# A change to a kernel

A Trainium2 kernel in Tile for eight cores. Each change is traced through the code before it is run; then its result is given, and at the end why.

## The inputs

From the reference program:

~~~python
kernel_name = 'mk_decoder_preln_d1_seqx_r4_3567b8'
~~~

The reference program's inputs, by name, type and shape, before any split over the cores:

~~~text
x: bfloat16 [64, 256, 256]
ctx_1024: bfloat16 [64, 120, 256]
L0_attn_W: bfloat16 [768, 256]
L0_attn_b: bfloat16 [768]
L0_xattn_Wq: bfloat16 [256, 256]
L0_xattn_Wkv: bfloat16 [32, 256]
L0_xattn_Wc: bfloat16 [256, 256]
L0_ffn_W_router: bfloat16 [256, 4]
L0_ffn_W1: bfloat16 [4, 256, 1024]
L0_ffn_b1: bfloat16 [4, 1024]
L0_ffn_Wo: bfloat16 [1024, 256]
L0_ffn_bo: bfloat16 [256]
L0_ffn_ln_gamma: bfloat16 [256]
L0_ffn_ln_beta: bfloat16 [256]
~~~

## The kernel

This version passes the check below. Lines that stand in the diff are not repeated here, as marked.

~~~python
from concourse import bass, mybir
from concourse.masks import make_identity
from concourse.kernels.custom_comms.mesh import tile_mesh_allgather_device
BF = mybir.dt.bfloat16
F32 = mybir.dt.float32
ALU = mybir.AluOpType
ACTF = mybir.ActivationFunctionType
AX = mybir.AxisListType
GROUPS = [list(range(8))]
NB = 8
M = 120
SCALE = 0.25
NEG = -1.0e30
def input_shard_spec():
# ... lines 15 to 115 stand in the diff
        for k in range(2):
            nc.tensor.transpose(pt[:, k, j * 128:(j + 1) * 128], src[:, j, k * 128:(k + 1) * 128], c.ident[:])
# ... lines 118 to 143 stand in the diff
            for k in range(2):
                o = which * 256 + m * 128
# ... lines 146 to 156 stand in the diff
    for s in range(2):
# ... lines 158 to 209 stand in the diff
        nc.tensor.transpose(pt[:, k, :], ctx[:, k * 128:(k + 1) * 128], c.ident[0:M, 0:M])
    kvT = wk.tile([128, 2, M], BF, tag="kvT", name="kvT")
    nc.vector.tensor_copy(out=kvT[:], in_=pt[:])
    mk = wk.tile([128, 2, M], BF, tag="mk", name="mk")
    pm = ps.tile([128, 2, M], F32, tag="mm", name="mk_ps")
    for eo in range(2):
        for k in range(2):
            nc.tensor.matmul(pm[:, eo, :], lhsT=c.wkeo[:, k, eo, :, :].rearrange("p g d -> p (g d)"), rhs=kvT[:, k, :],
                             start=(k == 0), stop=(k == 1))
    nc.vector.tensor_copy(out=mk[:], in_=pm[:])
    vx = wk.tile([M, 17], F32, tag="vx", name="vx")
    nc.gpsimd.memset(vx[:, 16:17], 1.0)
    pm2 = ps.tile([M, 16], F32, tag="mm", name="mv_ps")
    for k in range(2):
# ... lines 224 to 241 stand in the diff
            nc.tensor.matmul(sc[:, j, :], lhsT=qT[:, k, j * 128:(j + 1) * 128], rhs=kvT[:, k, :],
                             start=(k == 0), stop=(k == 1))
    mx = wk.tile([128, 2, 1], F32, tag="xmx", name="xmx")
    nc.vector.reduce_max(out=mx[:], in_=sc[:], axis=AX.X)
    oh = wk.tile([128, 2, M], BF, tag="xoh", name="xoh")
# ... lines 247 to 300 stand in the diff
        for k in range(2):
# ... lines 302 to 311 stand in the diff
            nc.tensor.matmul(lg[:, j, :], lhsT=xnT[:, k, j * 128:(j + 1) * 128], rhs=c.wr[:, k, :],
                             start=(k == 0), stop=(k == 1))
    mx = wk.tile([128, 2, 1], F32, tag="rmx", name="rmx")
    nc.vector.reduce_max(out=mx[:], in_=lg[:], axis=AX.X)
    eq = wk.tile([128, 2, 4], F32, tag="req", name="req")
# ... lines 317 to 324 stand in the diff
    for j in range(2):
        nc.tensor.transpose(pt[:, j * 128:(j + 1) * 128], ohb[:, j, :], c.ident[:])
    ohT = wk.tile([4, 256], BF, tag="ohT", name="ohT")
    nc.vector.tensor_copy(out=ohT[:], in_=pt[:])
    xmT = wk.tile([128, 4, 2, 256], BF, tag="xmT", name="xmT")
    for j in range(2):
        xm = wk.tile([128, 4, 256], BF, tag="xm", name="xm")
        for e in range(4):
            nc.vector.tensor_scalar(out=xm[:, e, :], in0=xn[:, j, :], scalar1=oh[:, j, e:e + 1], scalar2=None,
                                    op0=ALU.mult)
        pt = ps.tile([128, 8, 128], BF, tag="mm", name="xm_ps")
        for e in range(4):
            for k in range(2):
# ... lines 338 to 343 stand in the diff
        for ii in range(2):
            i = i2 * 2 + ii
            for e in range(4):
                for k in range(2):
                    nc.tensor.matmul(ph[:, ii, :], lhsT=c.w1[:, e, k, i * 128:(i + 1) * 128], rhs=xmT[:, e, k, :],
# ... lines 349 to 370 stand in the diff
    pid = nc.partition_id()
# ... lines 372 to 399 stand in the diff
~~~

## The check

Each version is built for the chip and then run in the instruction-level simulator with its race detector on. The run must end, and the outputs must be finite and agree with the reference within bounds. A version can fail by a data race, a semaphore race, a deadlock, NaN or inf, wrong values, a read of memory that it has not written, or a refusal by the build. The simulator fills memory that was never written with NaN and refuses most reads of bytes that still belong to an earlier tile. Tile gives a tile its slot at its first write; tiles of one tag take their slots in the order in which the code first writes them, while other ready work may be reordered; a deadlock over slots is found when the kernel is built.

## Change 1, to the kernel above

~~~diff
--- before.py
+++ after.py
@@ -15,101 +15,103 @@
     return {}
 class Consts:
     pass
-def load_consts(tc, nc, ins, cp, wp, ps):
+def load_consts(tc, nc, ins, cp, wp):
     c = Consts()
-    ident = cp.tile([128, 128], BF, name="ident")
-    make_identity(nc, ident[:])
-    c.ident = ident
-    w_raw = wp.tile([128, 6, 256], BF, name="w_raw")
-    nc.scalar.dma_start(out=w_raw[:], in_=ins["L0_attn_W"][:, :].rearrange("(i p) c -> p i c", p=128))
-    wq_raw = wp.tile([128, 2, 256], BF, name="wq_raw")
-    nc.scalar.dma_start(out=wq_raw[:], in_=ins["L0_xattn_Wq"][:, :].rearrange("(i p) c -> p i c", p=128))
-    wc_raw = wp.tile([128, 2, 256], BF, name="wc_raw")
-    nc.scalar.dma_start(out=wc_raw[:], in_=ins["L0_xattn_Wc"][:, :].rearrange("(i p) c -> p i c", p=128))
-    wkv_raw = wp.tile([32, 256], BF, name="wkv_raw")
-    nc.scalar.dma_start(out=wkv_raw[:], in_=ins["L0_xattn_Wkv"][:, :])
+    c.w_raw = wp.tile([128, 6, 256], BF, name="w_raw")
+    nc.scalar.dma_start(out=c.w_raw[:], in_=ins["L0_attn_W"][:, :].rearrange("(i p) c -> p i c", p=128))
+    brow = wp.tile([1, 512], BF, name="brow")
+    nc.scalar.dma_start(out=brow[:, 0:256], in_=ins["L0_attn_b"][0:256].unsqueeze(0))
+    nc.scalar.dma_start(out=brow[:, 256:512], in_=ins["L0_attn_b"][512:768].unsqueeze(0))
+    c.brow = brow
+    c.wq_raw = wp.tile([128, 2, 256], BF, name="wq_raw")
+    nc.scalar.dma_start(out=c.wq_raw[:], in_=ins["L0_xattn_Wq"][:, :].rearrange("(i p) c -> p i c", p=128))
+    c.wkv_raw = wp.tile([32, 256], BF, name="wkv_raw")
+    nc.scalar.dma_start(out=c.wkv_raw[:], in_=ins["L0_xattn_Wkv"][:, :])
+    c.wc_raw = wp.tile([128, 2, 256], BF, name="wc_raw")
+    nc.scalar.dma_start(out=c.wc_raw[:], in_=ins["L0_xattn_Wc"][:, :].rearrange("(i p) c -> p i c", p=128))
+    c.wr = cp.tile([128, 2, 4], BF, name="wr")
+    c.rows = wp.tile([1, 2, 256], BF, name="rows")
+    c.bo = cp.tile([1, 256], BF, name="bo")
     c.w1 = cp.tile([128, 4, 2, 1024], BF, name="w1")
-    nc.scalar.dma_start(out=c.w1[:], in_=ins["L0_ffn_W1"][:, :, :].rearrange("e (k p) i -> p e k i", p=128))
     c.wo = cp.tile([128, 8, 256], BF, name="wo")
-    nc.scalar.dma_start(out=c.wo[:], in_=ins["L0_ffn_Wo"][:, :].rearrange("(i p) o -> p i o", p=128))
     c.b1 = cp.tile([4, 1024], BF, name="b1")
-    nc.scalar.dma_start(out=c.b1[:], in_=ins["L0_ffn_b1"][:, :])
-    c.wr = cp.tile([128, 2, 4], BF, name="wr")
-    nc.scalar.dma_start(out=c.wr[:], in_=ins["L0_ffn_W_router"][:, :].rearrange("(k p) e -> p k e", p=128))
-    c.bv = cp.tile([1, 256], BF, name="bv")
-    nc.scalar.dma_start(out=c.bv[:], in_=ins["L0_attn_b"][512:768].unsqueeze(0))
-    bq_raw = wp.tile([128, 2], BF, name="bq_raw")
-    nc.scalar.dma_start(out=bq_raw[:], in_=ins["L0_attn_b"][0:256].rearrange("(i p) -> p i", p=128))
-    rows = wp.tile([1, 2, 256], BF, name="rows")
-    nc.scalar.dma_start(out=rows[:, 0, :], in_=ins["L0_ffn_ln_gamma"][:].unsqueeze(0))
-    nc.scalar.dma_start(out=rows[:, 1, :], in_=ins["L0_ffn_ln_beta"][:].unsqueeze(0))
-    c.bo = cp.tile([1, 256], BF, name="bo")
-    nc.scalar.dma_start(out=c.bo[:], in_=ins["L0_ffn_bo"][:].unsqueeze(0))
+    c.ident = cp.tile([128, 128], BF, name="ident")
+    make_identity(nc, c.ident[:])
     c.ones = cp.tile([128, 256], BF, name="ones")
     nc.vector.memset(c.ones[:], 1.0)
-    c.bq = cp.tile([128, 2], F32, name="bq")
-    nc.vector.tensor_copy(out=c.bq[:], in_=bq_raw[:])
-    def transposed(dst, src, n):
-        for i in range(n):
-            pt = ps.tile([128, 2, 128], BF, tag="mm", name="wt_ps")
-            for k in range(2):
-                nc.tensor.transpose(pt[:, k, :], src[:, i, k * 128:(k + 1) * 128], ident[:])
-            nc.vector.tensor_copy(out=dst[:, :, i * 128:(i + 1) * 128], in_=pt[:])
+    c.prio = cp.tile([128, 2, 4], F32, name="prio")
+    for e in range(4):
+        nc.gpsimd.memset(c.prio[:, :, e:e + 1], float(4 - e))
+    c.mhalf = cp.tile([128, 2], F32, name="mhalf")
+    nc.gpsimd.memset(c.mhalf[:], -0.5)
+    c.eps = cp.tile([128, 2], F32, name="eps")
+    nc.gpsimd.memset(c.eps[:, 0:1], 1e-5)
+    nc.gpsimd.memset(c.eps[:, 1:2], 0.0)
+    c.wkeo = cp.tile([128, 2, 2, 4, 32], BF, name="wkeo")
+    nc.gpsimd.memset(c.wkeo[:], 0.0)
+    return c
+def load_late(nc, ins, c):
+    nc.sync.dma_start(out=c.wr[:], in_=ins["L0_ffn_W_router"][:, :].rearrange("(k p) e -> p k e", p=128))
+    nc.sync.dma_start(out=c.rows[:, 0, :], in_=ins["L0_ffn_ln_gamma"][:].unsqueeze(0))
+    nc.sync.dma_start(out=c.rows[:, 1, :], in_=ins["L0_ffn_ln_beta"][:].unsqueeze(0))
+    nc.sync.dma_start(out=c.bo[:], in_=ins["L0_ffn_bo"][:].unsqueeze(0))
+    nc.sync.dma_start(out=c.b1[:], in_=ins["L0_ffn_b1"][:, :])
+    nc.sync.dma_start(out=c.w1[:], in_=ins["L0_ffn_W1"][:, :, :].rearrange("e (k p) i -> p e k i", p=128))
+    nc.sync.dma_start(out=c.wo[:], in_=ins["L0_ffn_Wo"][:, :].rearrange("(i p) o -> p i o", p=128))
+def transposed_weight(nc, ps, c, dst, src, n):
+    for i in range(n):
+        pt = ps.tile([128, 2, 128], BF, tag="mm", name="wt_ps")
+        for k in range(2):
+            nc.tensor.transpose(pt[:, k, :], src[:, i, k * 128:(k + 1) * 128], c.ident[:])
+        nc.vector.tensor_copy(out=dst[:, :, i * 128:(i + 1) * 128], in_=pt[:])
+def prep_attn_weights(nc, cp, ps, c):
     c.wT = cp.tile([128, 2, 768], BF, name="wT")
-    transposed(c.wT, w_raw, 6)
+    transposed_weight(nc, ps, c, c.wT, c.w_raw, 6)
+    c.bqv = cp.tile([128, 2], F32, name="bqv")
+    pt = ps.tile([128, 2, 1], F32, tag="mm", name="bq_ps")
+    for i in range(2):
+        nc.tensor.matmul(pt[:, i, :], lhsT=c.brow[:, i * 128:(i + 1) * 128], rhs=c.ones[0:1, 0:1], start=True, stop=True)
+    nc.vector.tensor_copy(out=c.bqv[:], in_=pt[:, :, 0])
+def prep_xattn_weights(nc, cp, ps, c):
     c.wqT = cp.tile([128, 2, 256], BF, name="wqT")
-    transposed(c.wqT, wq_raw, 2)
+    transposed_weight(nc, ps, c, c.wqT, c.wq_raw, 2)
     c.wcT = cp.tile([128, 2, 256], BF, name="wcT")
-    transposed(c.wcT, wc_raw, 2)
+    transposed_weight(nc, ps, c, c.wcT, c.wc_raw, 2)
     c.wkvT = cp.tile([128, 2, 32], BF, name="wkvT")
     pt = ps.tile([128, 2, 32], BF, tag="mm", name="wkvt_ps")
     for k in range(2):
-        nc.tensor.transpose(pt[:, k, :], wkv_raw[:, k * 128:(k + 1) * 128], ident[0:32, 0:32])
+        nc.tensor.transpose(pt[:, k, :], c.wkv_raw[:, k * 128:(k + 1) * 128], c.ident[0:32, 0:32])
     nc.vector.tensor_copy(out=c.wkvT[:], in_=pt[:])
-    c.wkeo = cp.tile([128, 2, 2, 4, 32], BF, name="wkeo")
-    nc.vector.memset(c.wkeo[:], 0.0)
     for k in range(2):
-        for g in range(4):
-            nc.vector.tensor_copy(out=c.wkeo[:, k, 0, g, 0:16], in_=c.wkvT[:, k, 0:16])
-            nc.vector.tensor_copy(out=c.wkeo[:, k, 1, g, 16:32], in_=c.wkvT[:, k, 0:16])
+        src = c.wkvT[:, k, 0:16].unsqueeze(1).to_broadcast([128, 4, 16])
+        nc.gpsimd.tensor_copy(out=c.wkeo[:, k, 0, :, 0:16], in_=src)
+        nc.gpsimd.tensor_copy(out=c.wkeo[:, k, 1, :, 16:32], in_=src)
+def prep_late(nc, cp, ps, c):
     c.gb = cp.tile([128, 2, 256], F32, name="gb")
     gps = ps.tile([128, 2, 256], F32, tag="mm", name="gb_ps")
-    nc.tensor.matmul(gps[:], lhsT=c.ones[0:1, 0:128], rhs=rows[:], start=True, stop=True)
+    nc.tensor.matmul(gps[:], lhsT=c.ones[0:1, 0:128], rhs=c.rows[:], start=True, stop=True)
     nc.vector.tensor_copy(out=c.gb[:], in_=gps[:])
-    pidx = wp.tile([128, 1], mybir.dt.int32, name="pidx")
-    nc.gpsimd.iota(pidx[:], pattern=[[0, 1]], base=0, channel_multiplier=1)
-    podd = wp.tile([128, 1], mybir.dt.int32, name="podd")
-    nc.vector.tensor_single_scalar(podd[:], pidx[:], 16, op=ALU.bitwise_and)
-    c.mo = cp.tile([128, 1], F32, name="mo")
-    nc.vector.tensor_scalar(out=c.mo[:], in0=podd[:], scalar1=1.0 / 16, scalar2=None, op0=ALU.mult)
-    c.me = cp.tile([128, 1], F32, name="me")
-    nc.vector.tensor_scalar(out=c.me[:], in0=podd[:], scalar1=-1.0 / 16, scalar2=1.0, op0=ALU.mult, op1=ALU.add)
-    c.tri = cp.tile([128, 2, 128], BF, name="tri")
-    nc.vector.memset(c.tri[:], 1.0)
-    nc.gpsimd.affine_select(out=c.tri[:], in_=c.tri[:], pattern=[[0, 2], [1, 128]], compare_op=ALU.is_ge,
-                            fill=0.0, base=0, channel_multiplier=-1)
-    c.triadd = cp.tile([128, 128], F32, name="triadd")
-    nc.gpsimd.memset(c.triadd[:], 0.0)
-    nc.gpsimd.affine_select(out=c.triadd[:], in_=c.triadd[:], pattern=[[-1, 128]], compare_op=ALU.is_ge,
-                            fill=NEG, base=0, channel_multiplier=1)
-    c.mhalf = cp.tile([128, 2], F32, name="mhalf")
-    nc.gpsimd.memset(c.mhalf[:], -0.5)
-    c.prio = cp.tile([128, 2, 4], F32, name="prio")
-    for e in range(4):
-        nc.gpsimd.memset(c.prio[:, :, e:e + 1], float(4 - e))
-    return c
-def layer_norm(nc, wk, c, x, out, eps, tag):
-    st = wk.tile([128, 2, 6], F32, tag="ln_st", name="ln_st")
-    mv = wk.tile([128, 2, 2], F32, tag="ln_mv", name="ln_mv")
+def ln_stats(nc, wk, x, tag):
+    st = wk.tile([128, 2, 6], F32, tag=tag + "st", name="ln_st")
+    mv = wk.tile([128, 2, 2], F32, tag=tag + "mv", name="ln_mv")
     for j in range(2):
         nc.vector.bn_stats(out=st[:, j, :], in_=x[:, j, :])
         nc.vector.bn_aggr(out=mv[:, j, :], in_=st[:, j, :])
-    rs = wk.tile([128, 2], F32, tag="ln_rs", name="ln_rs")
-    nc.gpsimd.tensor_scalar(out=rs[:], in0=mv[:, :, 1], scalar1=eps, scalar2=None, op0=ALU.add)
-    nc.gpsimd.tensor_tensor(out=rs[:], in0=rs[:], in1=c.mhalf[:], op=ALU.pow)
-    for j in range(2):
-        nc.vector.tensor_scalar(out=out[:, j, :], in0=x[:, j, :], scalar1=mv[:, j, 0:1], scalar2=rs[:, j:j + 1],
-                                op0=ALU.subtract, op1=ALU.mult)
+    return mv
+def rstd_act(nc, wk, c, mv, tag):
+    r = wk.tile([128, 2], F32, tag=tag + "rs", name="rs")
+    nc.scalar.activation(out=r[:], in_=mv[:, :, 1], func=ACTF.Ln, bias=c.eps[:, 0:1])
+    nc.scalar.activation(out=r[:], in_=r[:], func=ACTF.Exp, scale=-0.5)
+    return r
+def rstd_pool(nc, wk, c, mv, eps, tag):
+    r = wk.tile([128, 2], F32, tag=tag + "rs", name="rs")
+    nc.gpsimd.tensor_scalar(out=r[:], in0=mv[:, :, 1], scalar1=eps, scalar2=None, op0=ALU.add)
+    nc.gpsimd.tensor_tensor(out=r[:], in0=r[:], in1=c.mhalf[:], op=ALU.pow)
+    return r
+def ln_apply(eng, x, mv, r, out):
+    for j in range(2):
+        eng.tensor_scalar(out=out[:, j, :], in0=x[:, j, :], scalar1=mv[:, j, 0:1], scalar2=r[:, j:j + 1],
+                          op0=ALU.subtract, op1=ALU.mult)
 def transpose_tokens(nc, wk, ps, c, src, tag):
     pt = ps.tile([128, 2, 256], BF, tag="mm", name="tt_ps")
     for j in range(2):
@@ -118,26 +120,21 @@
     dst = wk.tile([128, 2, 256], BF, tag=tag, name=tag)
     nc.vector.tensor_copy(out=dst[:], in_=pt[:])
     return dst
-def normalize_heads(nc, wk, pv, out):
-    r = wk.tile([128, 16, 1], F32, tag="nh_r", name="nh_r")
-    nc.vector.reciprocal(out=r[:], in_=pv[:, :, 16:17])
-    nc.vector.tensor_tensor(out=out.rearrange("p (h d) -> p h d", h=16), in0=pv[:, :, 0:16],
-                            in1=r[:].to_broadcast([128, 16, 16]), op=ALU.mult)
-def softmax_rows(nc, wk, ps, c, s_ps, n, tag):
-    mx = wk.tile([128, 1], F32, tag="sm_mx", name="sm_mx")
-    nc.vector.reduce_max(out=mx[:], in_=s_ps[:, 0:n], axis=AX.X)
-    nb = wk.tile([128, 1], F32, tag="sm_nb", name="sm_nb")
-    nc.vector.tensor_scalar(out=nb[:], in0=mx[:], scalar1=-SCALE, scalar2=None, op0=ALU.mult)
-    p = wk.tile([128, 256], BF, tag="sm_p", name="sm_p")
-    nc.scalar.activation(out=p[:, 0:n], in_=s_ps[:, 0:n], func=ACTF.Exp, bias=nb[:], scale=SCALE)
-    return p
-def self_attn(nc, wk, ps, c, x, x1, true_max):
-    xn = wk.tile([128, 2, 256], BF, tag="xn", name="xn")
-    layer_norm(nc, wk, c, x, xn, 1e-5, "a")
-    xnT = transpose_tokens(nc, wk, ps, c, xn, "xnT")
-    qT = wk.tile([128, 2, 256], BF, tag="qT", name="qT")
-    kE = wk.tile([128, 2, 256], BF, tag="kE", name="kE")
-    kO = wk.tile([128, 2, 256], BF, tag="kO", name="kO")
+def normalize_half(nc, wk, pv, out):
+    r = wk.tile([128, 2, 8, 1], F32, tag="nh_r", name="nh_r")
+    nc.vector.reciprocal(out=r[:], in_=pv[:, :, :, 16:17])
+    nc.vector.tensor_tensor(out=out.rearrange("p j (h d) -> p j h d", h=8), in0=pv[:, :, :, 0:16],
+                            in1=r[:].to_broadcast([128, 2, 8, 16]), op=ALU.mult)
+def stage_a(nc, wk, ps, c, x, x1):
+    mv = ln_stats(nc, wk, x, "a")
+    r = rstd_act(nc, wk, c, mv, "a")
+    xn = wk.tile([128, 2, 256], BF, tag="xna", name="xna")
+    ln_apply(nc.vector, x, mv, r, xn)
+    yield
+    xnT = transpose_tokens(nc, wk, ps, c, xn, "xnTa")
+    yield
+    qk = wk.tile([128, 2, 2, 256], BF, tag="qk", name="qk")
+    qkS = wk.tile([128, 2, 2, 256], BF, tag="qkS", name="qkS")
     for which in range(2):
         pq = ps.tile([128, 2, 256], F32, tag="mm", name="pq")
         for m in range(2):
@@ -146,11 +143,13 @@
                 nc.tensor.matmul(pq[:, m, :], lhsT=c.wT[:, k, o:o + 128], rhs=xnT[:, k, :],
                                  start=(k == 0), stop=(k == 1))
         if which == 0:
-            nc.vector.tensor_tensor(out=qT[:], in0=pq[:], in1=c.bq[:].unsqueeze(2).to_broadcast([128, 2, 256]),
+            nc.vector.tensor_tensor(out=qk[:, 0, :, :], in0=pq[:], in1=c.bqv[:].unsqueeze(2).to_broadcast([128, 2, 256]),
                                     op=ALU.add)
         else:
-            nc.vector.tensor_scalar(out=kE[:], in0=pq[:], scalar1=c.me[:], scalar2=None, op0=ALU.mult)
-            nc.vector.tensor_scalar(out=kO[:], in0=pq[:], scalar1=c.mo[:], scalar2=None, op0=ALU.mult)
+            nc.vector.tensor_copy(out=qk[:, 1, :, :], in_=pq[:])
+    for g in range(4):
+        nc.sync.dma_start(out=qkS[32 * g:32 * g + 16, :, :, :], in_=qk[32 * g + 16:32 * g + 32, :, :, :])
+    yield
     v = wk.tile([128, 2, 16, 17], BF, tag="v", name="v")
     nc.gpsimd.memset(v[:, :, :, 16:17], 1.0)
     pvv = ps.tile([128, 2, 256], F32, tag="mm", name="pvv")
@@ -158,52 +157,36 @@
         for k in range(2):
             nc.tensor.matmul(pvv[:, s, :], lhsT=xnT[:, k, s * 128:(s + 1) * 128], rhs=c.wT[:, k, 512:768],
                              start=(k == 0), stop=False)
-        nc.tensor.matmul(pvv[:, s, :], lhsT=c.ones[0:1, 0:128], rhs=c.bv[:], start=False, stop=True)
+        nc.tensor.matmul(pvv[:, s, :], lhsT=c.ones[0:1, 0:128], rhs=c.brow[:, 256:512], start=False, stop=True)
     nc.vector.tensor_copy(out=v[:, :, :, 0:16], in_=pvv[:].rearrange("p s (h d) -> p s h d", h=16))
-    pv = [ps.tile([128, 16, 17], F32, tag="pv", name=f"pv{j}") for j in range(2)]
-    for hp in range(8):
-        m, g = hp // 4, hp % 4
-        rows = slice(32 * g, 32 * g + 32)
-        pT = wk.tile([128, 2, 3, 128], BF, tag="pT", name="pT")
-        if not true_max:
+    yield
+    for m in range(2):
+        pv = ps.tile([128, 2, 8, 17], F32, tag="pv", name="pva")
+        for g in range(4):
+            rows = slice(32 * g, 32 * g + 16)
+            pT = wk.tile([128, 2, 3, 128], BF, tag="pT", name="pT")
             sp = ps.tile([128, 2, 512], F32, tag="S", name="sp")
             for eo in range(2):
-                kk = kE if eo == 0 else kO
-                nc.tensor.matmul(sp[:, eo, 0:128], lhsT=kk[rows, m, 128:256], rhs=qT[rows, m, 128:256],
+                src = qk if eo == 0 else qkS
+                nc.tensor.matmul(sp[:, eo, 0:128], lhsT=src[rows, 1, m, 128:256], rhs=src[rows, 0, m, 128:256],
                                  start=True, stop=True)
-                nc.tensor.matmul(sp[:, eo, 128:384], lhsT=kk[rows, m, 0:128], rhs=qT[rows, m, 0:256],
+                nc.tensor.matmul(sp[:, eo, 128:384], lhsT=src[rows, 1, m, 0:128], rhs=src[rows, 0, m, 0:256],
                                  start=True, stop=True)
             nc.scalar.activation(out=pT[:].rearrange("p h b t -> p h (b t)"), in_=sp[:, :, 0:384],
                                  func=ACTF.Exp, scale=SCALE)
+            nc.gpsimd.affine_select(out=pT[:, :, 0:2, :], in_=pT[:, :, 0:2, :], pattern=[[0, 2], [0, 2], [1, 128]],
+                                    compare_op=ALU.is_ge, fill=0.0, base=0, channel_multiplier=-1)
             for eo in range(2):
-                nc.gpsimd.tensor_tensor(out=pT[:, eo, 0:2, :], in0=pT[:, eo, 0:2, :], in1=c.tri[:], op=ALU.mult)
-        else:
-            for eo in range(2):
-                kk = kE if eo == 0 else kO
-                for j in range(2):
-                    n = 128 * (j + 1)
-                    sp = ps.tile([128, 512], F32, tag="S", name="spt")
-                    nc.tensor.matmul(sp[:, 0:n], lhsT=qT[rows, m, j * 128:(j + 1) * 128], rhs=kk[rows, m, 0:n],
-                                     start=True, stop=True)
-                    nc.vector.tensor_tensor(out=sp[:, n - 128:n], in0=sp[:, n - 128:n], in1=c.triadd[:], op=ALU.add)
-                    p = softmax_rows(nc, wk, ps, c, sp, n, "a")
-                    pt = ps.tile([128, 2, 128], BF, tag="mm", name="pt_ps")
-                    for s in range(j + 1):
-                        nc.tensor.transpose(pt[:, s, :], p[:, s * 128:(s + 1) * 128], c.ident[:])
-                    if j == 0:
-                        nc.vector.tensor_copy(out=pT[:, eo, 1, :], in_=pt[:, 0, :])
-                    else:
-                        nc.vector.tensor_copy(out=pT[:, eo, 2, :], in_=pt[:, 0, :])
-                        nc.vector.tensor_copy(out=pT[:, eo, 0, :], in_=pt[:, 1, :])
-        for eo in range(2):
-            h = hp * 2 + eo
-            nc.tensor.matmul(pv[0][:, h, :], lhsT=pT[:, eo, 1, :], rhs=v[:, 0, h, :], start=True, stop=True)
-            nc.tensor.matmul(pv[1][:, h, :], lhsT=pT[:, eo, 2, :], rhs=v[:, 0, h, :], start=True, stop=False)
-            nc.tensor.matmul(pv[1][:, h, :], lhsT=pT[:, eo, 0, :], rhs=v[:, 1, h, :], start=False, stop=True)
-    for j in range(2):
-        at = wk.tile([128, 256], F32, tag="at", name="at")
-        normalize_heads(nc, wk, pv[j], at[:])
-        nc.gpsimd.tensor_tensor(out=x1[:, j, :], in0=at[:], in1=x[:, j, :], op=ALU.add)
+                h, hl = m * 8 + g * 2 + eo, g * 2 + eo
+                nc.tensor.matmul(pv[:, 0, hl, :], lhsT=pT[:, eo, 1, :], rhs=v[:, 0, h, :], start=True, stop=True)
+                nc.tensor.matmul(pv[:, 1, hl, :], lhsT=pT[:, eo, 2, :], rhs=v[:, 0, h, :], start=True, stop=False)
+                nc.tensor.matmul(pv[:, 1, hl, :], lhsT=pT[:, eo, 0, :], rhs=v[:, 1, h, :], start=False, stop=True)
+            yield
+        at = wk.tile([128, 2, 128], F32, tag="at", name="at")
+        normalize_half(nc, wk, pv, at[:])
+        cs = slice(m * 128, m * 128 + 128)
+        nc.gpsimd.tensor_tensor(out=x1[:, :, cs], in0=at[:], in1=x[:, :, cs], op=ALU.add)
+        yield
 def ctx_prep(nc, wk, ps, c, ctx):
     pt = ps.tile([128, 2, M], BF, tag="mm", name="ct_ps")
     for k in range(2):
@@ -224,18 +207,23 @@
         nc.tensor.matmul(pm2[:], lhsT=kvT[:, k, :], rhs=c.wkvT[:, k, 16:32], start=(k == 0), stop=(k == 1))
     nc.vector.tensor_copy(out=vx[:, 0:16], in_=pm2[:])
     return kvT, mk, vx
-def cross_attn(nc, wk, ps, c, x1, x2, prep, true_max):
-    kvT, mk, vx = prep
-    xn = wk.tile([128, 2, 256], BF, tag="xn", name="xn2")
-    layer_norm(nc, wk, c, x1, xn, 1e-5, "b")
-    xnT = transpose_tokens(nc, wk, ps, c, xn, "xnT")
+def stage_b(nc, wk, ps, c, ctx, x1, x2):
+    kvT, mk, vx = ctx_prep(nc, wk, ps, c, ctx)
+    yield
+    mv = ln_stats(nc, wk, x1, "b")
+    r = rstd_act(nc, wk, c, mv, "b")
+    xn = wk.tile([128, 2, 256], BF, tag="xnb", name="xnb")
+    ln_apply(nc.gpsimd, x1, mv, r, xn)
+    yield
+    xnT = transpose_tokens(nc, wk, ps, c, xn, "xnTb")
     pq = ps.tile([128, 2, 256], F32, tag="mm", name="pq2")
     for m in range(2):
         for k in range(2):
             nc.tensor.matmul(pq[:, m, :], lhsT=c.wqT[:, k, m * 128:(m + 1) * 128], rhs=xnT[:, k, :],
                              start=(k == 0), stop=(k == 1))
     qT = wk.tile([128, 2, 256], BF, tag="qT2", name="qT2")
-    nc.vector.tensor_copy(out=qT[:], in_=pq[:])
+    nc.scalar.copy(out=qT[:], in_=pq[:])
+    yield
     sc = ps.tile([128, 2, M], F32, tag="mm", name="sc")
     for j in range(2):
         for k in range(2):
@@ -247,54 +235,35 @@
     nc.vector.tensor_tensor(out=oh[:], in0=sc[:], in1=mx[:].to_broadcast([128, 2, M]), op=ALU.is_equal)
     nm = wk.tile([128, 2, 1], F32, tag="xnm", name="xnm")
     nc.vector.reduce_sum(out=nm[:], in_=oh[:], axis=AX.X)
-    nr = wk.tile([128, 2, 1], F32, tag="xnr", name="xnr")
-    nc.vector.reciprocal(out=nr[:], in_=nm[:])
     nrb = wk.tile([128, 2, 1], BF, tag="xnrb", name="xnrb")
-    nc.vector.tensor_copy(out=nrb[:], in_=nr[:])
+    with nc.allow_low_precision(reason="1/ties is a reciprocal of a small integer"):
+        nc.vector.reciprocal(out=nrb[:], in_=nm[:])
     cn = ps.tile([M, 1], F32, tag="mm", name="cn")
     for j in range(2):
         nc.tensor.matmul(cn[:], lhsT=oh[:, j, :], rhs=nrb[:, j, :], start=(j == 0), stop=(j == 1))
     vc = wk.tile([M, 17], BF, tag="vc", name="vc")
     nc.vector.tensor_scalar(out=vc[:], in0=vx[:], scalar1=cn[:], scalar2=None, op0=ALU.mult)
-    if true_max:
-        cr = ps.tile([1, M], F32, tag="mm", name="cr")
-        for j in range(2):
-            nc.tensor.matmul(cr[:], lhsT=nrb[:, j, :], rhs=oh[:, j, :], start=(j == 0), stop=(j == 1))
-        pen = wk.tile([1, M], BF, tag="pen", name="pen")
-        nc.vector.tensor_scalar(out=pen[:], in0=cr[:], scalar1=0.0, scalar2=NEG, op0=ALU.is_equal, op1=ALU.mult)
-    pv = [ps.tile([128, 16, 17], F32, tag="pv", name=f"xpv{j}") for j in range(2)]
-    for hq in range(4):
-        m = hq // 2
-        pT = wk.tile([M, 4, 256], BF, tag="pX", name="pX")
-        if not true_max:
+    yield
+    ao = wk.tile([128, 2, 256], BF, tag="ao", name="ao")
+    for m in range(2):
+        pv = ps.tile([128, 2, 8, 17], F32, tag="pv", name="pvb")
+        for gp in range(2):
+            pT = wk.tile([M, 4, 256], BF, tag="pX", name="pX")
             sp = ps.tile([M, 2, 2, 256], F32, tag="S", name="lp")
             for gi in range(2):
-                g = (hq % 2) * 2 + gi
+                g = gp * 2 + gi
                 rows = slice(32 * g, 32 * g + 32)
                 for eo in range(2):
                     nc.tensor.matmul(sp[:, gi, eo, :], lhsT=mk[rows, eo, :], rhs=qT[rows, m, :], start=True, stop=True)
             nc.scalar.activation(out=pT[:].rearrange("p h t -> p (h t)"),
                                  in_=sp[:].rearrange("p a b t -> p (a b t)"), func=ACTF.Exp, scale=SCALE)
-        else:
             for hh in range(4):
-                g = (hq % 2) * 2 + hh // 2
-                rows = slice(32 * g, 32 * g + 32)
                 for j in range(2):
-                    sp = ps.tile([128, 512], F32, tag="S", name="lpt")
-                    nc.tensor.matmul(sp[:, 0:M], lhsT=qT[rows, m, j * 128:(j + 1) * 128], rhs=mk[rows, hh % 2, :],
-                                     start=True, stop=False)
-                    nc.tensor.matmul(sp[:, 0:M], lhsT=c.ones[0:1, 0:128], rhs=pen[:], start=False, stop=True)
-                    p = softmax_rows(nc, wk, ps, c, sp, M, "x")
-                    pt = ps.tile([M, 128], BF, tag="mm", name="px_ps")
-                    nc.tensor.transpose(pt[:], p[:, 0:M], c.ident[:])
-                    nc.vector.tensor_copy(out=pT[:, hh, j * 128:(j + 1) * 128], in_=pt[:])
-        for hh in range(4):
-            for j in range(2):
-                nc.tensor.matmul(pv[j][:, hq * 4 + hh, :], lhsT=pT[:, hh, j * 128:(j + 1) * 128], rhs=vc[:],
-                                 start=True, stop=True)
-    ao = wk.tile([128, 2, 256], BF, tag="ao", name="ao")
-    for j in range(2):
-        normalize_heads(nc, wk, pv[j], ao[:, j, :])
+                    nc.tensor.matmul(pv[:, j, gp * 4 + hh, :], lhsT=pT[:, hh, j * 128:(j + 1) * 128], rhs=vc[:],
+                                     start=True, stop=True)
+            yield
+        normalize_half(nc, wk, pv, ao[:, :, m * 128:m * 128 + 128])
+        yield
     aoT = transpose_tokens(nc, wk, ps, c, ao, "aoT")
     py = ps.tile([128, 2, 256], F32, tag="mm", name="py")
     for j in range(2):
@@ -302,10 +271,14 @@
             nc.tensor.matmul(py[:, j, :], lhsT=aoT[:, k, j * 128:(j + 1) * 128], rhs=c.wcT[:, k, :],
                              start=(k == 0), stop=(k == 1))
     nc.vector.tensor_tensor(out=x2[:], in0=py[:], in1=x1[:], op=ALU.add)
-def ffn_dense(nc, wk, ps, c, x2, xo):
-    xn = wk.tile([128, 2, 256], BF, tag="xn3", name="xn3")
-    layer_norm(nc, wk, c, x2, xn, 1e-5, "c")
-    xnT = transpose_tokens(nc, wk, ps, c, xn, "xnT")
+    yield
+def stage_r(nc, wk, pst, ps, c, x2, out):
+    mv = ln_stats(nc, wk, x2, "c")
+    r = rstd_act(nc, wk, c, mv, "c")
+    xn = pst.tile([128, 2, 256], BF, name="xn3")
+    ln_apply(nc.vector, x2, mv, r, xn)
+    yield
+    xnT = transpose_tokens(nc, wk, ps, c, xn, "xnTc")
     lg = ps.tile([128, 2, 4], F32, tag="mm", name="lg")
     for j in range(2):
         for k in range(2):
@@ -317,8 +290,11 @@
     nc.vector.tensor_tensor(out=eq[:], in0=lg[:], in1=mx[:].to_broadcast([128, 2, 4]), op=ALU.is_equal)
     nc.vector.tensor_tensor(out=eq[:], in0=eq[:], in1=c.prio[:], op=ALU.mult)
     nc.vector.reduce_max(out=mx[:], in_=eq[:], axis=AX.X)
-    oh = wk.tile([128, 2, 4], F32, tag="roh", name="roh")
+    oh = pst.tile([128, 2, 4], F32, name="roh")
     nc.vector.tensor_tensor(out=oh[:], in0=eq[:], in1=mx[:].to_broadcast([128, 2, 4]), op=ALU.is_equal)
+    out.extend([xn, oh])
+    yield
+def stage_c(nc, wk, ps, c, xn, oh, x2, xo):
     ohb = wk.tile([128, 2, 4], BF, tag="rohb", name="rohb")
     nc.vector.tensor_copy(out=ohb[:], in_=oh[:])
     pt = ps.tile([4, 256], BF, tag="mm", name="oht_ps")
@@ -338,6 +314,7 @@
                 nc.tensor.transpose(pt[:, e * 2 + k, :], xm[:, e, k * 128:(k + 1) * 128], c.ident[:])
         nc.vector.tensor_copy(out=xmT[:, :, :, j * 128:(j + 1) * 128],
                               in_=pt[:].rearrange("p (e k) t -> p e k t", e=4))
+    yield
     hT = wk.tile([128, 8, 256], BF, tag="hT", name="hT")
     for i2 in range(4):
         ph = ps.tile([128, 2, 256], F32, tag="S", name="ph")
@@ -349,22 +326,39 @@
                                      start=(e == 0 and k == 0), stop=False)
             nc.tensor.matmul(ph[:, ii, :], lhsT=c.b1[:, i * 128:(i + 1) * 128], rhs=ohT[:], start=False, stop=True)
         nc.scalar.activation(out=hT[:, i2 * 2:i2 * 2 + 2, :], in_=ph[:], func=ACTF.Gelu)
-    py = ps.tile([128, 2, 256], F32, tag="mm", name="fy")
+        yield
+    py = ps.tile([128, 2, 256], F32, tag="pv", name="fy")
     for j in range(2):
         for i in range(8):
             nc.tensor.matmul(py[:, j, :], lhsT=hT[:, i, j * 128:(j + 1) * 128], rhs=c.wo[:, i, :],
                              start=(i == 0), stop=False)
-        nc.tensor.matmul(py[:, j, :], lhsT=c.ones[0:1, 0:128], rhs=c.bo[:], start=False, stop=True)
+        nc.tensor.matmul(py[:, j, :], lhsT=c.ones[0:1, 0:128], rhs=c.bo[:], start=False, stop=False)
+        nc.tensor.matmul(py[:, j, :], lhsT=c.ident[:], rhs=xn[:, j, :], start=False, stop=True)
+    yield
+    mv = ln_stats(nc, wk, py, "d")
+    r = rstd_pool(nc, wk, c, mv, 1e-12, "d")
+    z = wk.tile([128, 2, 256], F32, tag="z", name="z")
+    ln_apply(nc.vector, py, mv, r, z)
     y = wk.tile([128, 2, 256], F32, tag="y", name="y")
-    nc.vector.tensor_tensor(out=y[:], in0=py[:], in1=xn[:], op=ALU.add)
-    z = wk.tile([128, 2, 256], F32, tag="z", name="z")
-    layer_norm(nc, wk, c, y, z, 1e-12, "d")
     gam = c.gb[:, 0:1, :].to_broadcast([128, 2, 256])
     bet = c.gb[:, 1:2, :].to_broadcast([128, 2, 256])
-    nc.gpsimd.tensor_tensor(out=z[:], in0=z[:], in1=gam, op=ALU.mult)
     nc.gpsimd.tensor_tensor(out=y[:], in0=x2[:], in1=bet, op=ALU.add)
+    nc.vector.tensor_tensor(out=z[:], in0=z[:], in1=gam, op=ALU.mult)
     nc.gpsimd.tensor_tensor(out=xo[:], in0=z[:], in1=y[:], op=ALU.add)
-TRUE_MAX = False
+    yield
+def weave(*gens):
+    live = [[g, 0, n] for g, n in gens]
+    while live:
+        live.sort(key=lambda e: (e[1] + 0.5) / e[2])
+        e = live[0]
+        try:
+            next(e[0])
+            e[1] += 1
+        except StopIteration:
+            live.remove(e)
+def chain(*gens):
+    for g in gens:
+        yield from g
 def kernel(tc, ins, outs):
     nc = tc.nc
     x, ctx, out = ins["x"], ins["ctx_1024"], outs[0]
@@ -372,28 +366,41 @@
     with (
         tc.sbuf_pool(name="const", bufs=1) as cp,
         tc.sbuf_pool(name="wraw", bufs=1) as wp,
+        tc.sbuf_pool(name="state", bufs=1) as pst,
         tc.sbuf_pool(name="work", bufs=3) as wk,
         tc.psum_pool(name="psum", bufs=2) as ps,
     ):
-        xin = cp.tile([128, NB, 2, 256], BF, name="xin")
-        for b in range(NB):
-            nc.sync.dma_start(out=xin[:, b:b + 1, :, :],
-                              in_=x[bass.ds(pid * NB + b, 1), :, :].rearrange("b (j p) c -> p b j c", p=128))
+        nc.scalar.preload_act_table_set("natural_log_exp_and_others")
+        xin = [cp.tile([128, 2, 256], BF, name=f"xin{b}") for b in range(NB)]
+        def load_x(b):
+            nc.sync.dma_start(out=xin[b][:], in_=x[bass.ds(pid * NB + b, 1), :, :].rearrange("b (j p) c -> p (b j) c", p=128))
+        load_x(0)
+        c = load_consts(tc, nc, ins, cp, wp)
+        load_x(1)
         cin = cp.tile([M, NB, 256], BF, name="cin")
         nc.sync.dma_start(out=cin[:], in_=ctx[bass.ds(pid * NB, NB), :, :].rearrange("b m c -> m b c"))
-        c = load_consts(tc, nc, ins, cp, wp, ps)
-        x1 = [cp.tile([128, 2, 256], F32, name=f"x1_{b}") for b in range(NB)]
-        x2 = [cp.tile([128, 2, 256], F32, name=f"x2_{b}") for b in range(NB)]
-        for b in range(NB):
-            prep = ctx_prep(nc, wk, ps, c, cin[:, b, :])
-            self_attn(nc, wk, ps, c, xin[:, b, :, :], x1[b], TRUE_MAX)
-            cross_attn(nc, wk, ps, c, x1[b], x2[b], prep, TRUE_MAX)
-        for b in range(NB):
+        for b in range(2, NB):
+            load_x(b)
+        load_late(nc, ins, c)
+        x1 = [pst.tile([128, 2, 256], F32, name=f"x1_{b}") for b in range(NB)]
+        x2 = [pst.tile([128, 2, 256], F32, name=f"x2_{b}") for b in range(NB)]
+        st = [[] for _ in range(NB)]
+        A = lambda b: stage_a(nc, wk, ps, c, xin[b], x1[b])
+        B = lambda b: chain(stage_b(nc, wk, ps, c, cin[:, b, :], x1[b], x2[b]), stage_r(nc, wk, pst, ps, c, x2[b], st[b]))
+        prep_attn_weights(nc, cp, ps, c)
+        weave((A(0), 15))
+        prep_xattn_weights(nc, cp, ps, c)
+        prep_late(nc, cp, ps, c)
+        for b in range(1, NB):
+            weave((A(b), 15), (B(b - 1), 13))
+        weave((B(NB - 1), 13))
+        o = out.rearrange("(r b) (j p) c -> b p r j c", b=NB, p=128)
+        def C(b):
             xo = wk.tile([128, 2, 256], BF, tag="xo", name="xo")
-            ffn_dense(nc, wk, ps, c, x2[b], xo)
-            every = wk.tile([128, 8, 512], BF, tag="every", name="every")
+            yield from stage_c(nc, wk, ps, c, st[b][0], st[b][1], x2[b], xo)
+            every = wk.tile([128, 8, 512], BF, tag="every", name="every", bufs=2)
             tile_mesh_allgather_device(tc, every[:], xo[:].rearrange("p j c -> p (j c)"), "R p f -> S p R f",
                                        replica_groups=GROUPS)
-            o = out.rearrange("(r b) (j p) c -> b p r j c", b=NB, p=128)
             for j in range(2):
                 nc.sync.dma_start(out=o[b, :, :, j, :], in_=every[:, :, j * 256:(j + 1) * 256])
+        weave((chain(*[C(b) for b in range(0, NB, 2)]), 1), (chain(*[C(b) for b in range(1, NB, 2)]), 1.0001))
~~~

### Trace

1. The diff in order.
- `load_consts`: weights go to `wp`/`cp` tiles stored on `c`; new `brow` and `eps`; `eps` and `wkeo` memset on gpsimd.
- `load_late`, `prep_*`: late loads move to `nc.sync`; `bqv` comes from a one-row matmul; `wkeo` is filled by gpsimd copies.
- Layer norm is split into `ln_stats`, `rstd_act`, `rstd_pool`, `ln_apply`.
- `stage_a`: `qk`, `qkS` by four SBUF DMAs, per-half `pv` tile, `affine_select` as the causal mask.
- `stage_b`: context preparation moves inside, gpsimd normalisation, per-half `pv`, bf16 reciprocal.
- `stage_r`, `stage_c`: the old `ffn_dense` is cut in two; `xn` and `oh` now come from `pst` and pass through `out.extend([xn, oh])`.
- `weave`, `chain` and the new driver; pool `state` has `bufs=1`; `every` gets `bufs=2`.

2. PSUM banks. Tag `mm` is at most 2048 B, one bank, two slots: 2. Tag `pv` is 2·8·17·4 = 1088 B, or 2048 B for `fy`: one bank, two slots, 2. Tag `S` is 4096 B, two banks, two slots: 4. The total is 8 of 8. In `sp`, `[:, eo, 0:128]` and `[:, eo, 128:384]` stay inside bank `eo`. Space holds.

3. Does any accumulation group lose its bits to another start in the same bank? In `pv`, head `hl` runs `[:, 0, hl]` start/stop, then `[:, 1, hl]` start, then accumulate. No other start in that bank falls between that start and its accumulate, because these are adjacent in the code and Tile keeps the matmuls on one bank of a tile in queue order. In `py` the ident matmul closes each `j` before the next begins. The Trainium skill's PSUM page says a second open start would clear the first group's bits; here no two groups are open at once.

4. `qkS` rows. For g=0 the DMA writes partitions 0..15 from 16..31; for g=3 it writes 96..111 from 112..127. Reads use `rows = slice(32 * g, 32 * g + 16)`, exactly the written rows. Rows 16..31 of each group are unwritten and unread. The four groups' heads give h = m·8 + g·2 + eo, with the even head on rows 32g and the odd one on rows 32g+16 of the source. The indices agree.

5. The mask. `pT[:, :, 0:2, :]` is block 0 (s=1, t=1) and block 1 (s=0, t=0), with keys on partitions; `pattern` [1,128] on t with `channel_multiplier=-1` keeps t−s ≥ 0. Block 2 is the full off-diagonal. This is the same predicate as the removed `c.tri`. The removed `kE`/`kO` masks have no remaining reader.

6. New operands on gpsimd: `ln_apply(nc.gpsimd, x1, mv, r, xn)`, the `wkeo` copies and the `affine_select` all use SBUF. `rstd_pool` reads `mv` in SBUF; `ln_stats(nc, wk, py, "d")` reads PSUM on vector, which is allowed. `c.eps[:, 0:1]` is memset before the `Ln`. `c.rows`, `c.wr`, `c.b1` and `c.bo` are written by `load_late`, issued before `prep_late`. All names are written before being read.

7. Slots of pool `state`. `x1` and `x2` use `name=f"x1_{b}"`, giving eight separate names; they are live together in one-buffer pools, as in the removed `cp` version, so a distinct name gives a distinct slot. In `stage_r` the calls are `pst.tile([128, 2, 256], BF, name="xn3")` and `pst.tile([128, 2, 4], F32, name="roh")`, with no tag and no b in the name, the variables always `xn` and `oh`. Whether the default tag is the variable name or the given name, all eight trips share one tag, hence one slot each.

8. Does tile xn(0) release before xn(1) is first written? Its last readers are in `stage_c(0)`: `in0=xn[:, j, :]` in the `xm` multiply and `rhs=xn[:, j, :]` in the `fy` group. `stage_c` starts only in the last `weave`, after `weave((B(NB - 1), 13))`. In code order: `weave((A(1), 15), (B(0), 13))` writes xn(0); `weave((A(2), 15), (B(1), 13))` writes xn(1), and so on through xn(7); C(0) follows them all. So xn(1)'s `ln_apply` waits for readers traced later.

9. Could the scheduler hoist `stage_c(0)` ahead of xn(1)? Its data, xn(0), oh(0) and x2(0), are ready. Its first step needs `pt = ps.tile([4, 256], BF, tag="mm", name="oht_ps")`. Tag `mm` is first written in code order. Ahead of it in that order stands `transpose_tokens(nc, wk, ps, c, xn, "xnTc")` of `stage_r(1)`, whose `tt_ps` is an `mm` tile and whose first write reads xn(1). So `oht_ps` of C(0) waits for `tt_ps` of trip 1, which waits for xn(1), which waits for xn(0)'s slot, which waits for `stage_c(0)`'s `fy`. That `fy` also needs `xmT` and `hT`, which depend on `xm_ps` and `S` tiles behind the same order.

10. Is there another way out of the ring? `oh(0)` in slot `roh` has readers only in `stage_c(0)` too, `ohb` and `scalar1=oh[:, j, e:e + 1]`. The two slots of `mm` do not help, since order rather than count blocks. The ring has four links: slot xn, `tt_ps` of trip 1, order of `mm`, `stage_c(0)`. It does not depend on timing; trip 1 of the eight meets it on every schedule.

11. Remaining places. `every` at 8192 B × 2 and `w1` at 16 KiB stay far from the partition limit. `C(b)` is a generator, so `st[b][0]` is read only after `stage_r` has filled the list. The reciprocal to bf16 stands inside `allow_low_precision`. None of these adds a fault.

12. Weighing: the only certain fault is the single `xn3`/`roh` slot in a pool of `bufs=1`, carried across eight batches while the consumer comes after all producers. It is a cycle over slots, independent of data, and should surface when the schedule is built, before any value exists. The forecast is a deadlock; what could overturn it is only a default tag that differs per call, which the distinct `f"x1_{b}"` names speak against.

Verdict before the run: it deadlocks (chance of passing: 7 in 100).

### Result

The version deadlocked.

~~~text
concourse.bass_interp.DeadlockException: Deadlock detected!
Tile xna_2170 (needed by I-2171, InstTensorScalarPtr from kernel.py::113) is waiting for a slot of tag 'xna' (without tag= or offset=, a tile's tag is its name) of pool 'work' (bufs=3); all of that tag's slots are held by xna_1129, xna_1476, xna_1823.
Tile vx_2185 (needed by I-2186, InstMemset from kernel.py::204) is waiting for a slot of tag 'vx' (without tag= or offset=, a tile's tag is its name) of pool 'work' (bufs=3); all of that tag's slots are held by vx_1144, vx_1491, vx_1838.
Tile v_2242 (needed by I-2243, InstMemset from kernel.py::154) is waiting for a slot of tag 'v' (without tag= or offset=, a tile's tag is its name) of pool 'work' (bufs=3); all of that tag's slots are held by v_1201, v_1548, v_1895.
Tile xn3_1092 (needed by I-1093, InstTensorScalarPtr from kernel.py::113) is waiting for a slot of tag 'xn3' (without tag= or offset=, a tile's tag is its name) of pool 'state' (bufs=1); all of that tag's slots are held by xn3_745.
If the tiles on a line above must be live at the same time, raise bufs= for their tag or give some of them another tag.
Core 0, ins I-1101, InstMatmult from kernel.py::119 deadlocked waiting for instruction I-1093, InstTensorScalarPtr from kernel.py::113 to complete in instruction I-1101
Core 0, ins I-1102, InstMatmult from kernel.py::119 deadlocked waiting for instruction I-1093, InstTensorScalarPtr from kernel.py::113 to complete in instruction I-1102
Core 0, ins I-1102, InstMatmult from kernel.py::119 deadlocked waiting for instruction I-1101, InstMatmult from kernel.py::119 to start in instruction I-1102
Core 0, ins I-1103, InstMatmult from kernel.py::119 deadlocked waiting for instruction I-1101, InstMatmult from kernel.py::119 to start in instruction I-1103
Core 0, ins I-1104, InstMatmult from kernel.py::119 deadlocked waiting for instructi
~~~

## Trying a fix

Steps 7 to 10 found this fault: xn3_1092 waits for the one slot of 'state' that xn3_745 holds, and I-1101 waits for I-1093. A repair can supply per-batch storage for both carried tiles; xin[b], dead after stage_a(b), holds xn without more space, and roh gets NB slots.

~~~diff
--- before.py
+++ after.py
@@ -273,8 +273,7 @@
     nc.vector.tensor_tensor(out=x2[:], in0=py[:], in1=x1[:], op=ALU.add)
     yield
-def stage_r(nc, wk, pst, ps, c, x2, out):
+def stage_r(nc, wk, pst, ps, c, x2, xn, out):
     mv = ln_stats(nc, wk, x2, "c")
     r = rstd_act(nc, wk, c, mv, "c")
-    xn = pst.tile([128, 2, 256], BF, name="xn3")
     ln_apply(nc.vector, x2, mv, r, xn)
     yield
@@ -291,5 +290,5 @@
     nc.vector.tensor_tensor(out=eq[:], in0=eq[:], in1=c.prio[:], op=ALU.mult)
     nc.vector.reduce_max(out=mx[:], in_=eq[:], axis=AX.X)
-    oh = pst.tile([128, 2, 4], F32, name="roh")
+    oh = pst.tile([128, 2, 4], F32, tag="roh", name="roh", bufs=NB)
     nc.vector.tensor_tensor(out=oh[:], in0=eq[:], in1=mx[:].to_broadcast([128, 2, 4]), op=ALU.is_equal)
     out.extend([xn, oh])
@@ -387,5 +386,5 @@
         st = [[] for _ in range(NB)]
         A = lambda b: stage_a(nc, wk, ps, c, xin[b], x1[b])
-        B = lambda b: chain(stage_b(nc, wk, ps, c, cin[:, b, :], x1[b], x2[b]), stage_r(nc, wk, pst, ps, c, x2[b], st[b]))
+        B = lambda b: chain(stage_b(nc, wk, ps, c, cin[:, b, :], x1[b], x2[b]), stage_r(nc, wk, pst, ps, c, x2[b], xin[b], st[b]))
         prep_attn_weights(nc, cp, ps, c)
         weave((A(0), 15))
~~~

No producer then waits for a slot whose readers stand in stage_c: xin[b] has the same shape and dtype, and its last reads precede x1[b], hence x2[b]. SBUF shrinks by the 1024 B of xn3 and grows by 7 × 32 B for roh. The waits for xna, vx and v should clear with the ring. What remains is that the deadlock hid everything later, such as a fault in the woven collectives; a pass is likelier than not. Chance of passing: 77 in 100.

The patched version passed the check.

The run confirms the repair for the check only; the patched version was not run on a chip. The patch cures the fault: every carried `xn` and `oh` has its own storage. It adds no real order, since `x2[b]` already depends on the last reads of `xin[b]`. It gives up the input copy in `xin[b]` after `stage_r`. No run tested the `roh` hunk alone.

## Why change 1 failed

Two rules decide the case: the message's, that without `tag=` or `offset=` a tile's tag is its name, and the check's, that tiles of one tag are first written in code order. Before the change `ffn_dense` wrote `xn` and `oh` and read them for the last time within one call, so a batch's readers were traced before the next batch's write, and the tiles came from `work` with `bufs=3`.

On a chip. The build stops while the instructions are being ordered, so no program exists and nothing reaches a chip.

On a chip. The build stops while the instructions are being ordered, so no program exists and nothing reaches a chip.

The trace in hindsight. The forecast was right, and by the real cause. Steps 7 to 9 decided it: one slot for eight batches, readers traced after all writers, and the `mm` order that bars hoisting.

One statement is too loose to settle the space, though the verdict does not rest on it: step 11's "stay far from the partition limit" holds for the two items it names (8192 B twice and 16 KiB), but it takes no total. Counted from the printed tiles, `const` and `wraw` take about 51 KiB per partition, `state` 33 KiB and `work` 122 KiB, about 206 KiB together, where the Trainium skill's SBUF page gives about 208 KiB usable. By this count seven more slots for each of `xn3` and `roh`, 7 × (1024 + 32) = 7392 B, would not have fitted without room made elsewhere. The patched version needs 800 B less than the failing one, because `xin[b]` holds `xn`.

The doubt left in step 12, a default tag that differs per call, is settled by the message's rule. `roh` is not named in the message; it has the same form, and the patched version gives it eight slots too.

To carry over. When a change splits a loop so that a tile made per batch is consumed only after all batches have been produced, count the slots of its tag: a fixed name with no `tag=`, or a fixed `tag=`, gives all batches the same slots, and `bufs=1` makes that one. If there are fewer slots than batches, check whether the consumer can still run early, given the order of its other tags; if it cannot, each batch needs its own storage.
